# A change to a kernel

A Trainium2 kernel in raw Bass. Each change is traced through the code before it is run; then its result is given, and at the end why.

## The inputs

From the reference program:

~~~python
kernel_name = 'mk_perceiver_d1_seqx_r8_0be8db'
~~~

The reference program's inputs, by name, type and shape:

~~~text
x: float32 [1, 64, 512]
ctx_4096: float32 [1, 6272, 512]
L0_xattn_Wq: float32 [512, 4096]
L0_xattn_bq: float32 [4096]
L0_xattn_Wkv: float32 [512, 2048]
L0_xattn_bkv: float32 [2048]
L0_xattn_Wo: float32 [4096, 512]
L0_xattn_bo: float32 [512]
L0_attn_codes_attn: int32 [4, 512, 512]
L0_attn_scales_attn: float32 [4, 512, 8]
L0_attn_codes_gu: int32 [2, 1792, 512]
L0_attn_scales_gu: float32 [2, 1792, 8]
L0_attn_codes_down: int32 [512, 1792]
L0_attn_scales_down: float32 [512, 28]
L0_attn_lora_A_h: float32 [6, 16, 512]
L0_attn_lora_A_down: float32 [16, 1792]
L0_attn_lora_B_attn: float32 [4, 512, 16]
L0_attn_lora_B_gu: float32 [2, 1792, 16]
L0_attn_lora_B_down: float32 [512, 16]
L0_ffn_W_base: float32 [512, 512]
L0_ffn_b_base: float32 [512]
L0_ffn_enc0: float32 [32, 512]
L0_ffn_enc1: float32 [8, 512]
L0_ffn_coefs0: float32 [3, 512, 32]
L0_ffn_coefs1: float32 [3, 512, 8]
L0_ffn_mask0: bool [3, 512, 32]
L0_ffn_mask1: bool [3, 512, 8]
~~~

## The kernel

This version passes the check below. Parts that the changes do not touch are left out, as marked.

~~~python
from contextlib import ExitStack
import numpy as np
import concourse.bass as bass
from concourse import mybir
ALU = mybir.AluOpType
ACT = mybir.ActivationFunctionType
AX_X = mybir.AxisListType.X
F32 = mybir.dt.float32
F32R = mybir.dt.float32r
I32 = mybir.dt.int32
U16 = mybir.dt.uint16
U8 = mybir.dt.uint8
P = 128
HID = 512
KT = HID // P
TOK = 64
KEYS = 6272
D = 128
NKV = 8
G = 4
NH = NKV * G
ROWS = G * TOK
RT = ROWS // P
CT = 7
CHUNK = CT * P
NCH = KEYS // CHUNK
HALF = CHUNK // 2
SCALE = float(1.0 / np.sqrt(D))
FFN = 1792
FT = FFN // P
RANK = 16
R0, R1, NEXP = 32, 8, 3
RR = R0 + R1
QBLK = 64
# ... lines 35 to 38 left out
TW = 512
ATT_TILES = 4 * KT
GU_COLS = 2 * FFN // TW
GU_TILES = KT * GU_COLS
NT = ATT_TILES + GU_TILES + FT
EXTRA = NT - NCH * NKV
HW = TW // 2
PIECE = CHUNK // 4
PIECES = KT * (CHUNK // PIECE)
PAIR_PIECES = (5, 5, 5, 1)
EPS = 1e-5
LOWEST = -3.0e38
def split_matmuls(nc, out, hi, lo, rhi, rlo, start=True, stop=True):
    nc.tensor.matmul(out, hi, rhi, start=start, stop=False)
    nc.tensor.matmul(out, hi, rlo, start=False, stop=False)
    return nc.tensor.matmul(out, lo, rhi, start=False, stop=stop)
def wait_apart(eng, sem, value, passed):
    eng.wait_ge(sem, value)
    eng.sem_inc(passed, 1)
def perceiver_block(nc, x, x_t, ctx_t, wq, bq, wkv, bk, bv, wo, bo, codes, scales, lora_a, lora_a_down, lora_b,
                    lora_b_down, w_base, b_base, enc, coefs, mask, fourier, ident_in, out):
    with ExitStack() as top:
        def sem(name):
            return top.enter_context(nc.semaphore(name))
        def sb(stack, name, shape, dt):
            return stack.enter_context(nc.sbuf_tensor(name, shape, dt))
        def psum(stack, name, shape):
            return stack.enter_context(nc.psum_tensor(name, shape, F32))
        weights = nc.dram_tensor("expanded_weights", [NT - EXTRA, P, TW], F32).ap()
        four_dram = nc.dram_tensor("folded_fourier", [RR, HID], F32).ap()
        ident = sb(top, "ident", [P, P], F32)
        acc = sb(top, "acc", [P, NKV, RT, D], F32)
        denom = sb(top, "denom", [P, NKV, RT], F32)
        maxes = sb(top, "maxes", [P, NKV, RT, 3], F32)
        bv_sb = sb(top, "bv_sb", [P, NKV], F32)
        phase1 = ExitStack()
        wkv_hi = sb(phase1, "wkv_hi", [P, KT, 2 * NKV * D], F32R)
        wkv_lo = sb(phase1, "wkv_lo", [P, KT, 2 * NKV * D], F32R)
        q_hi = sb(phase1, "q_hi", [P, NKV, ROWS], F32R)
        q_lo = sb(phase1, "q_lo", [P, NKV, ROWS], F32R)
        bk_sb = sb(phase1, "bk_sb", [P, NKV], F32)
        even_hi = sb(phase1, "ctx_even_hi", [P, KT, CHUNK], F32R)
        even_lo = sb(phase1, "ctx_even_lo", [P, KT, CHUNK], F32R)
        prologue(nc, ctx_t, x, wq, bq, wkv, bk, bv, coefs, mask, fourier, ident_in, ident, acc, denom, maxes,
                 bv_sb, bk_sb, four_dram, wkv_hi, wkv_lo, q_hi, q_lo, even_hi, even_lo, sem, sb, psum)
        attention(nc, ctx_t, codes, scales, weights, ident, acc, denom, maxes, bk_sb,
                  wkv_hi, wkv_lo, q_hi, q_lo, even_hi, even_lo, sem, sb, psum)
        phase1.close()
        tail(nc, codes, scales, wo, bo, weights, lora_a, lora_a_down, lora_b, lora_b_down, w_base, b_base, enc, out,
             ident, x_t, acc, denom, bv_sb, four_dram, sem, sb, psum)
def prologue(nc, ctx_t, x, wq, bq, wkv, bk, bv, coefs, mask, fourier, ident_in, ident, acc, denom, maxes, bv_sb,
             bk_sb, four_dram, wkv_hi, wkv_lo, q_hi, q_lo, ctx_hi, ctx_lo, sem, sb, psum):
    STAGES = 3
    WQ_SLOTS = 3
    NG = NH // 8
    CTX_LOADS = KT // 2
    with ExitStack() as st:
        x_sb = sb(st, "x_in_sb", [TOK, HID], F32)
        w_four = sb(st, "w_four_out", [RR, HID], F32)
# ... lines 98 to 100 left out
        xt = sb(st, "xt0", [P, KT, TOK], F32)
# ... lines 102 to 129 left out
        LOADS = KT + CTX_LOADS
        block = st.enter_context(nc.Block())
        @block.sync
        def _(sp):
            sp.dma_start(x_sb[:], x).then_inc(x_in, 16)
            sp.dma_start(ident[:], ident_in).then_inc(x_in, 16)
            for dst, src in ((bq_sb, bq), (bk_sb, bk), (bv_sb, bv)):
                sp.dma_start(dst[:], src).then_inc(vecs_in, 16)
            for g in range(NG * 2):
                if g >= WQ_SLOTS:
                    sp.wait_ge(q_psum, g - WQ_SLOTS + 1)
                sp.dma_start(wq_sb[:, g % WQ_SLOTS], wq[:, :, g * TW:(g + 1) * TW]).then_inc(
                    wq_in[g % WQ_SLOTS], 16)
            sp.wait_ge(folded_out, 1)
            sp.dma_start(four_dram, w_four[:]).then_inc(four_stored, 16)
            sp.wait_ge(four_stored, 16)
        @block.scalar
        def _(act):
            def load(n):
                src, place, _, _ = staged(n)
                act.dma_start(place, src).then_inc(stage_in[n % STAGES], 16)
            for n in range(STAGES):
                load(n)
            act.wait_ge(var_ready, 1)
            nc.scalar.activation(mv[:, 3:4], mv[:, 2:3], ACT.Sqrt).then_inc(std_ready, 1)
            for n in range(LOADS):
                _, place, hi, _ = staged(n)
                act.wait_ge(stage_in[n % STAGES], 16 * (n // STAGES + 1))
                nc.scalar.activation(hi, place, ACT.Copy).then_inc(stage_rounded, 1)
                if n >= 1 and n - 1 + STAGES < LOADS:
                    act.wait_ge(stage_split, n)
                    load(n - 1 + STAGES)
        @block.gpsimd
        def _(pool):
            pool.dma_start(co[:], coefs).then_inc(coef_in, 16)
            pool.dma_start(mk[:], mask).then_inc(coef_in, 16)
            pool.dma_start(four[:], fourier).then_inc(coef_in, 16)
            nc.gpsimd.memset(acc[:], 0.0)
            nc.gpsimd.memset(denom[:], 0.0)
            nc.gpsimd.memset(maxes[:], LOWEST)
            pool.wait_ge(coef_in, 48)
            nc.gpsimd.tensor_copy(cm[:], mk[:]).then_inc(masked, 1)
            pool.wait_ge(masked, 1)
            nc.gpsimd.tensor_tensor(cm[:], cm[:], co[:], ALU.mult).then_inc(masked, 1)
            pool.wait_ge(masked, 2)
            nc.gpsimd.tensor_tensor(ws[:], cm[:, :, 0, :], cm[:, :, 1, :], ALU.add).then_inc(masked, 1)
            pool.wait_ge(masked, 3)
            nc.gpsimd.tensor_tensor(ws[:], ws[:], cm[:, :, 2, :], ALU.add).then_inc(summed, 1)
# ... lines 178 to 240 left out
def attention(nc, ctx_t, codes, scales, weights, ident, acc, denom, maxes, bk_sb,
              wkv_hi, wkv_lo, q_hi, q_lo, even_hi, even_lo, sem, sb, psum):
    with ExitStack() as st:
# ... lines 244 to 259 left out
        scale = sb(st, "scale", [P, TW], F32)
# ... lines 261 to 285 left out
        NB = NCH * NKV
        KV_USES = CT + 4
# ... lines 288 to 639 left out
            def take(b, bit, slot, other):
                return nc.vector.copy_predicated(leaf[:, b, slot, :], bit[:, b * HW:(b + 1) * HW], leaf[:, b, other, :])
# ... lines 642 to 658 left out
            def both_halves(n, *choices):
                for choose in choices:
                    for b in range(2):
                        choose(n, b)
# ... lines 663 to 704 left out
            both_halves(NB - 1, high_by_bit1, high_by_bit2, all_by_bit3)
            add_output(NB - 1, NKV - 1)
def tail(nc, codes, scales, wo, bo, weights, lora_a, lora_a_down, lora_b, lora_b_down, w_base, b_base, enc, out,
         ident, x_t, acc, denom, bv_sb, four_dram, sem, sb, psum):
    PAIRS = (NH + NT - EXTRA) // 2
    WB = 16
    XW = EXTRA * TW
    with ExitStack() as st:
        wring = sb(st, "wring", [P, WB, 2, TW], F32)
        o_n = sb(st, "o_n", [P, NKV, RT, D], F32)
        rden = sb(st, "rden", [P, NKV, RT], F32)
        ot = sb(st, "ot", [P, NKV, ROWS], F32)
        xt = sb(st, "xt", [P, KT, TOK], F32)
        xt_bo = sb(st, "xt_bo", [P, KT, TOK], F32)
        w_four = sb(st, "w_four", [RR, HID], F32)
        bo_sb = sb(st, "bo_sb", [P, KT], F32)
        bb_sb = sb(st, "bb_sb", [TOK, HID], F32)
        la = sb(st, "la", [P, KT, 6 * RANK], F32)
        lad = sb(st, "lad", [P, FT, RANK], F32)
        lb_qkv = sb(st, "lb_qkv", [3 * RANK, HID], F32)
        lb_o = sb(st, "lb_o", [RANK, HID], F32)
        lb_gu = sb(st, "lb_gu", [RANK, 2, FFN], F32)
        lb_d = sb(st, "lb_d", [RANK, HID], F32)
        wb = sb(st, "wb", [P, KT, HID], F32)
        en = sb(st, "en", [P, KT, RR], F32)
        xa_t = sb(st, "xa_t", [P, KT, TOK], F32)
        zt = sb(st, "zt", [P, KT, TOK], F32)
        at = sb(st, "at", [P, KT, TOK], F32)
        yt = sb(st, "yt", [P, KT, TOK], F32)
        y_xa = sb(st, "y_xa", [P, KT, TOK], F32)
        xb_t = sb(st, "xb_t", [P, KT, TOK], F32)
        z2t = sb(st, "z2t", [P, KT, TOK], F32)
        ht = sb(st, "ht", [P, FT, TOK], F32)
        gate = sb(st, "gate", [P, 2, 4, 2, TOK], F32)
        z = sb(st, "z", [TOK, HID], F32)
        z2 = sb(st, "z2", [TOK, HID], F32)
        res = sb(st, "res", [TOK, HID], F32)
        sums = sb(st, "sums", [TOK, HID], F32)
        e_qkv = sb(st, "e_qkv", [3 * RANK, TOK], F32)
        e_small = sb(st, "e_small", [RANK, 4, TOK], F32)
        e_f = sb(st, "e_f", [RR, TOK], F32)
# ... lines 746 to 750 left out
        x_bits = sb(st, "x_bits", [P, 4, XW], U16)
        x_base = sb(st, "x_base", [P, 8], F32)
        x_leaf = sb(st, "x_leaf", [P, 8, XW], F32)
        pa = psum(st, "pa", [P, KT, 512])
        pb = psum(st, "pb", [P, KT, 512])
        w_in = [sem(f"w_in{i}") for i in range(WB)]
        w_used, small_in, x_in = sem("w_used"), sem("small_in"), sem("extra_in")
        smalls = [(bo_sb[:], bo), (xt[:], x_t), (la[:], lora_a), (lb_qkv[:], lora_b[0:3 * RANK, 0:HID]),
                  (lb_o[:], lora_b[3 * RANK:4 * RANK, 0:HID]), (lb_gu[:, 0, :], lora_b[4 * RANK:5 * RANK, :]),
                  (lb_gu[:, 1, :], lora_b[5 * RANK:6 * RANK, :]), (lad[:], lora_a_down), (lb_d[:], lora_b_down),
                  (bb_sb[:], b_base.partition_broadcast(TOK)), (en[:], enc), (w_four[:], four_dram), (wb[:], w_base)]
        names = {}
        def step(name):
            if name not in names:
                names[name] = sem(name)
            return names[name]
        block = st.enter_context(nc.Block())
        @block.sync
        def _(sp):
            for n in range(PAIRS):
                if n >= WB:
                    sp.wait_ge(w_used, n - WB + 1)
                src = wo[2 * n:2 * n + 2] if 2 * n < NH else weights[2 * n - NH:2 * n - NH + 2]
                sp.dma_start(wring[:, n % WB], src.rearrange("t p c -> p t c")).then_inc(w_in[n % WB], 16)
            sp.wait_ge(step("final"), 1)
            sp.dma_start(out, res[:]).then_inc(step("stored"), 16)
            sp.wait_ge(step("stored"), 16)
        @block.gpsimd
        def _(pool):
            for e in range(EXTRA):
                tile = slice(e * TW, (e + 1) * TW)
                pool.dma_start(x_code[:, tile], codes[NT - EXTRA + e]).then_inc(x_in, 16)
                for b in range(2):
                    pool.dma_start(x_scale[b * QBLK:(b + 1) * QBLK, tile],
                                   scales[NT - EXTRA + e, b].partition_broadcast(QBLK)).then_inc(x_in, 16)
            for j in range(8):
                m = nc.gpsimd.memset(x_base[:, j:j + 1], NF4[2 * j])
            m.then_inc(step("leaf_bases"), 1)
            pool.wait_ge(x_in, 48 * EXTRA)
            nc.gpsimd.tensor_copy(x_code16[:], x_code[:]).then_inc(step("extra_narrow"), 1)
            pool.wait_ge(small_in, 16 * len(smalls))
            nc.gpsimd.tensor_tensor(xt_bo[:], xt[:], bo_sb[:].unsqueeze(2).broadcast_to([P, KT, TOK]),
                                    ALU.add).then_inc(step("xt_bo"), 1)
            pool.wait_ge(step("extra_chosen"), 1)
            nc.gpsimd.tensor_tensor(x_leaf[:, 1, :], x_leaf[:, 0, :], x_scale[:], ALU.mult).then_inc(
                step("extra_ready"), 1)
        @block.scalar
        def _(act):
            for dst, src in smalls:
                act.dma_start(dst, src).then_inc(small_in, 16)
            act.wait_ge(step("leaf_bases"), 1)
            act.wait_ge(step("extra_bits"), 1)
            for j in range(8):
                nc.scalar.activation(x_leaf[:, j, :], x_bits[:, 0, :], ACT.Identity, bias=x_base[:, j:j + 1],
                                     scale=NF4[2 * j + 1] - NF4[2 * j]).then_inc(step("extra_leaves"), 1)
            def root(n):
                act.wait_ge(step(f"variance{n}"), 1)
                nc.scalar.activation(mv[:, n, 3:4], mv[:, n, 2:3], ACT.Sqrt).then_inc(step(f"deviation{n}"), 1)
            root(0)
            for c in range(GU_COLS):
                act.wait_ge(step("gu_psum"), c + 1)
                if c >= 2:
                    act.wait_ge(step("h_ready"), c - 1)
                bank = pa if c % 2 else pb
                nc.scalar.activation(gate[:, c % 2, 0], bank[:, 0:2, 0:TOK], ACT.Exp, scale=-1.0).then_inc(
                    step("exp_gate"), 1)
            root(1)
        @block.vector
        def _(dve):
            nc.vector.reciprocal(rden[:], denom[:]).then_inc(step("reciprocals"), 1)
            dve.wait_ge(step("reciprocals"), 1)
            for h in range(NKV):
                for r in range(RT):
                    m = nc.vector.tensor_scalar(o_n[:, h, r, :], acc[:, h, r, :], rden[:, h, r:r + 1], None, ALU.mult)
                m.then_inc(step("divided"), 1)
            for h in range(NKV):
                dve.wait_ge(step("attn_turned"), h + 1)
                nc.vector.tensor_scalar(ot[:, h, :], pb[:, h % 2, 0:ROWS], bv_sb[:, h:h + 1], None,
                                        ALU.add).then_inc(step("attn_t"), 1)
            dve.wait_ge(step("extra_narrow"), 1)
            for bit in range(4):
                m = nc.vector.tensor_scalar(x_bits[:, bit, :], x_code16[:], 1 << bit, None, ALU.bitwise_and)
            m.then_inc(step("extra_bits"), 1)
            def take(bit, slot, other):
                return nc.vector.copy_predicated(x_leaf[:, slot, :], x_bits[:, bit, :], x_leaf[:, other, :])
            for j in range(0, 8, 2):
                dve.wait_ge(step("extra_leaves"), j + 2)
# ... lines 838 to 842 left out
            m.then_inc(step("by_bit2"), 1)
            dve.wait_ge(step("by_bit2"), 1)
            take(3, 0, 4).then_inc(step("extra_chosen"), 1)
            dve.wait_ge(step("xt_bo"), 1)
            dve.wait_ge(w_used, NH // 2)
            nc.vector.tensor_tensor(xa_t[:], pa[:, :, 0:TOK], xt_bo[:], ALU.add).then_inc(step("xa_t"), 1)
            def norm(n, rows, dst):
                dve.wait_ge(step(f"rows{n}"), 1)
                nc.vector.bn_stats(stats[:, n], rows).then_inc(step(f"moments{n}"), 1)
                dve.wait_ge(step(f"moments{n}"), 1)
                nc.vector.bn_aggr(mv[:, n, 0:2], stats[:, n]).then_inc(step(f"mean{n}"), 1)
                dve.wait_ge(step(f"mean{n}"), 1)
                nc.vector.tensor_scalar(mv[:, n, 2:3], mv[:, n, 1:2], EPS, None, ALU.add).then_inc(step(f"variance{n}"), 1)
                dve.wait_ge(step(f"deviation{n}"), 1)
                nc.vector.reciprocal(mv[:, n, 2:3], mv[:, n, 3:4]).then_inc(step(f"inverse{n}"), 1)
                dve.wait_ge(step(f"inverse{n}"), 1)
                nc.vector.tensor_scalar(dst, rows, mv[:, n, 0:1], mv[:, n, 2:3], ALU.subtract,
                                        ALU.mult).then_inc(step(f"normed{n}"), 1)
            def turned(name, dst, bank):
                dve.wait_ge(step(f"{name}_turned"), 1)
                nc.vector.tensor_copy(dst[:], bank[:, 0:KT * TOK].rearrange("p (k t) -> p k t", k=KT)).then_inc(
                    step(f"{name}_t"), 1)
            norm(0, pb[0:TOK, 2, :], z[:])
            turned("z", zt, pb[:, 3, :])
            dve.wait_ge(step("low_qkv"), 1)
            nc.vector.tensor_copy(e_qkv[:], pa[0:3 * RANK, 0, 0:TOK]).then_inc(step("e_qkv"), 1)
            dve.wait_ge(step("qkv_psum"), 1)
            nc.vector.tensor_scalar(at[:], pb[:, :, 0:TOK], 1.0 / 3.0, None, ALU.mult).then_inc(step("a_t"), 1)
            dve.wait_ge(step("low_o"), 1)
            nc.vector.tensor_copy(e_small[:, 0], pb[0:RANK, 0, 0:TOK]).then_inc(step("e_o"), 1)
            dve.wait_ge(step("o_psum_t"), 1)
            nc.vector.tensor_tensor(yt[:], pa[:, :, 0:TOK], zt[:], ALU.add).then_inc(step("y_t"), 1)
            for j in range(2):
                dve.wait_ge(step("low_gu"), j + 1)
                nc.vector.tensor_copy(e_small[:, 1 + j], pa[0:RANK, j, 0:TOK]).then_inc(step("e_gu"), 1)
            nc.vector.tensor_tensor(y_xa[:], yt[:], xa_t[:], ALU.add).then_inc(step("y_plus_xa"), 1)
            for c in range(GU_COLS):
                bank = pa if c % 2 else pb
                dve.wait_ge(step("exp_gate"), c + 1)
                nc.vector.tensor_scalar(gate[:, c % 2, 1], gate[:, c % 2, 0], 1.0, None, ALU.add).then_inc(
                    step("one_plus"), 1)
                dve.wait_ge(step("one_plus"), c + 1)
                nc.vector.reciprocal(gate[:, c % 2, 2], gate[:, c % 2, 1]).then_inc(step("sigmoid"), 1)
                dve.wait_ge(step("sigmoid"), c + 1)
                nc.vector.tensor_tensor(gate[:, c % 2, 3], gate[:, c % 2, 2], bank[:, 0:2, 0:TOK],
                                        ALU.mult).then_inc(step("silu"), 1)
                dve.wait_ge(step("silu"), c + 1)
                nc.vector.tensor_tensor(ht[:, 2 * c:2 * c + 2, :], gate[:, c % 2, 3], bank[:, 2:4, 0:TOK],
                                        ALU.mult).then_inc(step("h_ready"), 1)
            dve.wait_ge(step("low_d"), 1)
            nc.vector.tensor_copy(e_small[:, 3], pb[0:RANK, 0, 0:TOK]).then_inc(step("e_d"), 1)
            dve.wait_ge(step("y_plus_xa"), 1)
            dve.wait_ge(step("d_psum"), 1)
            nc.vector.tensor_tensor(xb_t[:], pa[:, :, 0:TOK], y_xa[:], ALU.add).then_inc(step("xb_t"), 1)
            norm(1, pb[0:TOK, 1, :], z2[:])
            nc.vector.tensor_tensor(sums[:], pb[0:TOK, 1, :], bb_sb[:], ALU.add).then_inc(step("with_bb"), 1)
            turned("z2", z2t, pb[:, 2, :])
            dve.wait_ge(step("low_f"), 1)
            nc.vector.tensor_copy(e_f[:], pb[0:RR, 3, 0:TOK]).then_inc(step("e_f"), 1)
            dve.wait_ge(step("f_psum"), 1)
            dve.wait_ge(step("with_bb"), 1)
            nc.vector.tensor_tensor(res[:], pa[0:TOK, 0, :], sums[:], ALU.add).then_inc(step("final"), 1)
        @block.tensor
        def _(pe):
            used = [0]
            def product(dst, w, rhs, start, stop=False):
                for o in range(KT):
                    m = nc.tensor.matmul(dst[:, o, 0:TOK], w[:, o * P:(o + 1) * P], rhs, start=start, stop=stop)
                return m
            def stream(dst, rhs, first, last=False):
                n = used[0]
                used[0] += 1
                pe.wait_ge(w_in[n % WB], 16 * (n // WB + 1))
                for j in range(2):
                    m = product(dst, wring[:, n % WB, j], rhs[j], first and j == 0, last and j == 1)
                m.then_inc(w_used, 1)
            def low_rank(dst, lb, e):
                for o in range(KT):
                    m = nc.tensor.matmul(dst[:, o, 0:TOK], lb[:, o * P:(o + 1) * P], e, start=False, stop=True)
                return m
            def to_rows(src, dst, name):
                for k in range(KT):
                    m = nc.tensor.transpose(dst[:, k * P:(k + 1) * P], src[:, k, :], ident[:])
                m.then_inc(step(name), 1)
            def turn(name, src, dst):
                for k in range(KT):
                    m = nc.tensor.transpose(dst[:, k * TOK:(k + 1) * TOK], src[:, k * P:(k + 1) * P],
                                            ident[0:TOK, 0:TOK])
                m.then_inc(step(f"{name}_turned"), 1)
            def into_rank(dst, lhs, rhs, name):
                for k in range(len(lhs)):
                    m = nc.tensor.matmul(dst, lhs[k], rhs[k], start=(k == 0), stop=(k == len(lhs) - 1))
                m.then_inc(step(name), 1)
            for h in range(NKV):
                pe.wait_ge(step("divided"), h + 1)
                if h >= 2:
                    pe.wait_ge(step("attn_t"), h - 1)
                for r in range(RT):
                    m = nc.tensor.transpose(pb[:, h % 2, r * P:(r + 1) * P], o_n[:, h, r, :], ident[:])
                m.then_inc(step("attn_turned"), 1)
            for n in range(NH // 2):
                h = 2 * n
                pe.wait_ge(step("attn_t"), h // G + 1)
                stream(pa, [ot[:, h // G, (h % G + j) * TOK:(h % G + j + 1) * TOK] for j in range(2)], n == 0,
                       n == NH // 2 - 1)
            pe.wait_ge(step("xa_t"), 1)
            to_rows(xa_t, pb[0:TOK, 2, :], "rows0")
            pe.wait_ge(step("normed0"), 1)
            turn("z", z, pb[:, 3, :])
            pe.wait_ge(small_in, 16 * len(smalls))
            pe.wait_ge(step("z_t"), 1)
            zts = [zt[:, k] for k in range(KT)]
            into_rank(pa[0:3 * RANK, 0, 0:TOK], [la[:, k, 0:3 * RANK] for k in range(KT)], zts, "low_qkv")
            for n in range(3 * KT // 2):
                k = 2 * n % KT
                stream(pb, zts[k:k + 2], n == 0)
            pe.wait_ge(step("e_qkv"), 1)
            low_rank(pb, lb_qkv, e_qkv[:]).then_inc(step("qkv_psum"), 1)
            pe.wait_ge(step("a_t"), 1)
            ats = [at[:, k] for k in range(KT)]
            into_rank(pb[0:RANK, 0, 0:TOK], [la[:, k, 3 * RANK:4 * RANK] for k in range(KT)], ats, "low_o")
            for n in range(KT // 2):
                stream(pa, ats[2 * n:2 * n + 2], n == 0)
            pe.wait_ge(step("e_o"), 1)
            low_rank(pa, lb_o, e_small[:, 0]).then_inc(step("o_psum_t"), 1)
            pe.wait_ge(step("y_t"), 1)
            yts = [yt[:, k] for k in range(KT)]
            for j in range(2):
                into_rank(pa[0:RANK, j, 0:TOK], [la[:, k, (4 + j) * RANK:(5 + j) * RANK] for k in range(KT)], yts,
                          "low_gu")
            for c in range(GU_COLS):
                bank = pa if c % 2 else pb
                if c >= 2:
                    pe.wait_ge(step("h_ready"), c - 1)
                if c == 1:
                    pe.wait_ge(step("e_gu"), 2)
                for n in range(KT // 2):
                    stream(bank, yts[2 * n:2 * n + 2], n == 0)
                pe.wait_ge(step("e_gu"), 2)
                for o in range(4):
                    j, blk = o // 2, 2 * c + o % 2
                    m = nc.tensor.matmul(bank[:, o, 0:TOK], lb_gu[:, j, blk * P:(blk + 1) * P], e_small[:, 1 + j],
                                         start=False, stop=True)
                m.then_inc(step("gu_psum"), 1)
            for n in range((FT - EXTRA) // 2):
                pe.wait_ge(step("h_ready"), max(n + 1, GU_COLS - 1))
                stream(pa, [ht[:, 2 * n + j] for j in range(2)], n == 0)
            pe.wait_ge(step("h_ready"), GU_COLS)
            into_rank(pb[0:RANK, 0, 0:TOK], [lad[:, t] for t in range(FT)], [ht[:, t] for t in range(FT)], "low_d")
            pe.wait_ge(step("extra_ready"), 1)
            for e in range(EXTRA):
                product(pa, x_leaf[:, 1, e * TW:(e + 1) * TW], ht[:, FT - EXTRA + e], False)
            pe.wait_ge(step("e_d"), 1)
            low_rank(pa, lb_d, e_small[:, 3]).then_inc(step("d_psum"), 1)
            pe.wait_ge(step("xb_t"), 1)
            to_rows(xb_t, pb[0:TOK, 1, :], "rows1")
            pe.wait_ge(step("normed1"), 1)
            turn("z2", z2, pb[:, 2, :])
            pe.wait_ge(step("z2_t"), 1)
            into_rank(pb[0:RR, 3, 0:TOK], [en[:, k] for k in range(KT)], [z2t[:, k] for k in range(KT)], "low_f")
            for k in range(KT):
                nc.tensor.matmul(pa[0:TOK, 0, :], z2t[:, k], wb[:, k], start=(k == 0), stop=False)
            pe.wait_ge(step("e_f"), 1)
            nc.tensor.matmul(pa[0:TOK, 0, :], e_f[:], w_four[:], start=False, stop=True).then_inc(step("f_psum"), 1)
def fourier_matrix(n):
    t = np.arange(n)
    rows = np.zeros((n, n))
# ... lines 1010 to 1015 left out
def kernel(**inputs):
# ... lines 1017 to 1021 left out
    def k_tiles(m):
        return m.reshape(-1, P, m.shape[1]).transpose(1, 0, 2)
# ... lines 1024 to 1029 left out
    def all_tiles(f, att, gate_up, down):
        both = gate_up.reshape(2, GU_COLS, TW // 2, -1).transpose(1, 0, 2, 3).reshape(GU_COLS, TW, -1)
        return _np.concatenate([f(m) for m in att] + [f(m) for m in both] + [f(down)])
    lb_gu = a["L0_attn_lora_B_gu"]
    lb = _np.zeros((6 * RANK, FFN), _np.float32)
# ... lines 1035 to 1039 left out
    mask = _np.concatenate([a["L0_ffn_mask0"], a["L0_ffn_mask1"]], 2)
    laid = {
        "x": a["x"].reshape(TOK, HID),
        "x_t": k_tiles(a["x"].reshape(TOK, HID).T),
        "ctx_t": a["ctx_4096"].reshape(NCH, CHUNK, KT, P).transpose(0, 2, 3, 1),
        "wq": k_tiles(a["L0_xattn_Wq"]),
        "bq": a["L0_xattn_bq"].reshape(NH, D).T,
        "wkv": k_tiles(a["L0_xattn_Wkv"]),
        "bk": a["L0_xattn_bkv"][:NKV * D].reshape(NKV, D).T,
        "bv": a["L0_xattn_bkv"][NKV * D:].reshape(NKV, D).T,
        "wo": a["L0_xattn_Wo"].reshape(NH, D, HID),
        "bo": a["L0_xattn_bo"].reshape(KT, P).T,
        "codes": all_tiles(weight_tiles, a["L0_attn_codes_attn"], a["L0_attn_codes_gu"], a["L0_attn_codes_down"]),
        "scales": all_tiles(scale_tiles, a["L0_attn_scales_attn"], a["L0_attn_scales_gu"], a["L0_attn_scales_down"]),
        "lora_a": k_tiles(a["L0_attn_lora_A_h"].reshape(6 * RANK, HID).T),
        "lora_a_down": k_tiles(a["L0_attn_lora_A_down"].T),
# ... lines 1056 to 1067 left out
    for name, m in laid.items():
        m = _np.ascontiguousarray(m)
        arrays[f"in_{name}"] = m
        args.append(nc.dram_tensor(f"in_{name}", m.shape, _mybir.dt.from_np(m.dtype), kind="ExternalInput").ap())
    args.append(nc.dram_tensor("out_x", (TOK, HID), _mybir.dt.float32, kind="ExternalOutput").ap())
# ... lines 1073 to 1076 left out
~~~

## The check

Each version is built for the chip and then run in the instruction-level simulator with its race detector on. The run must end, and the outputs must be finite and agree with the reference within bounds. A version can fail by a data race, a semaphore race, a deadlock, NaN or inf, wrong values, a read of memory that it has not written, or a refusal by the build. The simulator fills memory that was never written with NaN and refuses most reads of bytes that still belong to an earlier tile.

## Change 1, to the kernel above

~~~diff
--- before.py
+++ after.py
@@ -55,7 +55,7 @@
 def wait_apart(eng, sem, value, passed):
     eng.wait_ge(sem, value)
     eng.sem_inc(passed, 1)
-def perceiver_block(nc, x, x_t, ctx_t, wq, bq, wkv, bk, bv, wo, bo, codes, scales, lora_a, lora_a_down, lora_b,
+def perceiver_block(nc, x, ctx_t, wq, bq, wkv, bk, bv, wo, bo, codes, scales, lora_a, lora_a_down, lora_b,
                     lora_b_down, w_base, b_base, enc, coefs, mask, fourier, ident_in, out):
     with ExitStack() as top:
         def sem(name):
@@ -85,7 +85,7 @@
                   wkv_hi, wkv_lo, q_hi, q_lo, even_hi, even_lo, sem, sb, psum)
         phase1.close()
         tail(nc, codes, scales, wo, bo, weights, lora_a, lora_a_down, lora_b, lora_b_down, w_base, b_base, enc, out,
-             ident, x_t, acc, denom, bv_sb, four_dram, sem, sb, psum)
+             ident, x, acc, denom, bv_sb, four_dram, sem, sb, psum)
 def prologue(nc, ctx_t, x, wq, bq, wkv, bk, bv, coefs, mask, fourier, ident_in, ident, acc, denom, maxes, bv_sb,
              bk_sb, four_dram, wkv_hi, wkv_lo, q_hi, q_lo, ctx_hi, ctx_lo, sem, sb, psum):
     STAGES = 3
@@ -705,19 +705,18 @@
             both_halves(NB - 1, high_by_bit1, high_by_bit2, all_by_bit3)
             add_output(NB - 1, NKV - 1)
 def tail(nc, codes, scales, wo, bo, weights, lora_a, lora_a_down, lora_b, lora_b_down, w_base, b_base, enc, out,
-         ident, x_t, acc, denom, bv_sb, four_dram, sem, sb, psum):
+         ident, x, acc, denom, bv_sb, four_dram, sem, sb, psum):
     PAIRS = (NH + NT - EXTRA) // 2
-    WB = 16
+    WB = 13
     XW = EXTRA * TW
     with ExitStack() as st:
         wring = sb(st, "wring", [P, WB, 2, TW], F32)
-        o_n = sb(st, "o_n", [P, NKV, RT, D], F32)
         rden = sb(st, "rden", [P, NKV, RT], F32)
         ot = sb(st, "ot", [P, NKV, ROWS], F32)
-        xt = sb(st, "xt", [P, KT, TOK], F32)
-        xt_bo = sb(st, "xt_bo", [P, KT, TOK], F32)
+        x_sb = sb(st, "x_sb", [TOK, HID], F32)
+        x_bo = sb(st, "x_bo", [TOK, HID], F32)
         w_four = sb(st, "w_four", [RR, HID], F32)
-        bo_sb = sb(st, "bo_sb", [P, KT], F32)
+        bo_sb = sb(st, "bo_sb", [TOK, HID], F32)
         bb_sb = sb(st, "bb_sb", [TOK, HID], F32)
         la = sb(st, "la", [P, KT, 6 * RANK], F32)
         lad = sb(st, "lad", [P, FT, RANK], F32)
@@ -727,19 +726,22 @@
         lb_d = sb(st, "lb_d", [RANK, HID], F32)
         wb = sb(st, "wb", [P, KT, HID], F32)
         en = sb(st, "en", [P, KT, RR], F32)
-        xa_t = sb(st, "xa_t", [P, KT, TOK], F32)
+        qkv_sum = sb(st, "qkv_sum", [P, KT, TW], F32)
+        xa = sb(st, "xa", [TOK, HID], F32)
+        z = sb(st, "z", [TOK, HID], F32)
+        av = sb(st, "av", [TOK, HID], F32)
+        y = sb(st, "y", [TOK, HID], F32)
+        y_xa = sb(st, "y_xa", [TOK, HID], F32)
+        xb = sb(st, "xb", [TOK, HID], F32)
+        z2 = sb(st, "z2", [TOK, HID], F32)
+        sums = sb(st, "sums", [TOK, HID], F32)
+        res = sb(st, "res", [TOK, HID], F32)
         zt = sb(st, "zt", [P, KT, TOK], F32)
         at = sb(st, "at", [P, KT, TOK], F32)
         yt = sb(st, "yt", [P, KT, TOK], F32)
-        y_xa = sb(st, "y_xa", [P, KT, TOK], F32)
-        xb_t = sb(st, "xb_t", [P, KT, TOK], F32)
         z2t = sb(st, "z2t", [P, KT, TOK], F32)
+        gate = sb(st, "gate", [TOK, 2, 5, 2 * P], F32)
         ht = sb(st, "ht", [P, FT, TOK], F32)
-        gate = sb(st, "gate", [P, 2, 4, 2, TOK], F32)
-        z = sb(st, "z", [TOK, HID], F32)
-        z2 = sb(st, "z2", [TOK, HID], F32)
-        res = sb(st, "res", [TOK, HID], F32)
-        sums = sb(st, "sums", [TOK, HID], F32)
         e_qkv = sb(st, "e_qkv", [3 * RANK, TOK], F32)
         e_small = sb(st, "e_small", [RANK, 4, TOK], F32)
         e_f = sb(st, "e_f", [RR, TOK], F32)
@@ -751,11 +753,12 @@
         x_bits = sb(st, "x_bits", [P, 4, XW], U16)
         x_base = sb(st, "x_base", [P, 8], F32)
         x_leaf = sb(st, "x_leaf", [P, 8, XW], F32)
-        pa = psum(st, "pa", [P, KT, 512])
-        pb = psum(st, "pb", [P, KT, 512])
+        pb = [psum(st, f"pb{i}", [P, 512]) for i in range(8)]
+        WO_BANK, TURN_BANK, RANK_BANK, QKV_BANK, DOWN_BANK = 2, 3, 4, 5, 7
+        GU_BANKS = (5, 6)
         w_in = [sem(f"w_in{i}") for i in range(WB)]
         w_used, small_in, x_in = sem("w_used"), sem("small_in"), sem("extra_in")
-        smalls = [(bo_sb[:], bo), (xt[:], x_t), (la[:], lora_a), (lb_qkv[:], lora_b[0:3 * RANK, 0:HID]),
+        smalls = [(bo_sb[:], bo.partition_broadcast(TOK)), (x_sb[:], x), (la[:], lora_a), (lb_qkv[:], lora_b[0:3 * RANK, 0:HID]),
                   (lb_o[:], lora_b[3 * RANK:4 * RANK, 0:HID]), (lb_gu[:, 0, :], lora_b[4 * RANK:5 * RANK, :]),
                   (lb_gu[:, 1, :], lora_b[5 * RANK:6 * RANK, :]), (lad[:], lora_a_down), (lb_d[:], lora_b_down),
                   (bb_sb[:], b_base.partition_broadcast(TOK)), (en[:], enc), (w_four[:], four_dram), (wb[:], w_base)]
@@ -789,8 +792,7 @@
             pool.wait_ge(x_in, 48 * EXTRA)
             nc.gpsimd.tensor_copy(x_code16[:], x_code[:]).then_inc(step("extra_narrow"), 1)
             pool.wait_ge(small_in, 16 * len(smalls))
-            nc.gpsimd.tensor_tensor(xt_bo[:], xt[:], bo_sb[:].unsqueeze(2).broadcast_to([P, KT, TOK]),
-                                    ALU.add).then_inc(step("xt_bo"), 1)
+            nc.gpsimd.tensor_tensor(x_bo[:], x_sb[:], bo_sb[:], ALU.add).then_inc(step("x_bo"), 1)
             pool.wait_ge(step("extra_chosen"), 1)
             nc.gpsimd.tensor_tensor(x_leaf[:, 1, :], x_leaf[:, 0, :], x_scale[:], ALU.mult).then_inc(
                 step("extra_ready"), 1)
@@ -810,10 +812,9 @@
             for c in range(GU_COLS):
                 act.wait_ge(step("gu_psum"), c + 1)
                 if c >= 2:
-                    act.wait_ge(step("h_ready"), c - 1)
-                bank = pa if c % 2 else pb
-                nc.scalar.activation(gate[:, c % 2, 0], bank[:, 0:2, 0:TOK], ACT.Exp, scale=-1.0).then_inc(
-                    step("exp_gate"), 1)
+                    act.wait_ge(step("one_plus"), c - 1)
+                nc.scalar.activation(gate[:, c % 2, 0], pb[GU_BANKS[c % 2]][0:TOK, 0:2 * P], ACT.Exp,
+                                     scale=-1.0).then_inc(step("exp_gate"), 1)
             root(1)
         @block.vector
         def _(dve):
@@ -821,16 +822,30 @@
             dve.wait_ge(step("reciprocals"), 1)
             for h in range(NKV):
                 for r in range(RT):
-                    m = nc.vector.tensor_scalar(o_n[:, h, r, :], acc[:, h, r, :], rden[:, h, r:r + 1], None, ALU.mult)
+                    m = nc.vector.tensor_scalar(acc[:, h, r, :], acc[:, h, r, :], rden[:, h, r:r + 1], None, ALU.mult)
                 m.then_inc(step("divided"), 1)
             for h in range(NKV):
                 dve.wait_ge(step("attn_turned"), h + 1)
-                nc.vector.tensor_scalar(ot[:, h, :], pb[:, h % 2, 0:ROWS], bv_sb[:, h:h + 1], None,
+                nc.vector.tensor_scalar(ot[:, h, :], pb[h % 2][:, 0:ROWS], bv_sb[:, h:h + 1], None,
                                         ALU.add).then_inc(step("attn_t"), 1)
             dve.wait_ge(step("extra_narrow"), 1)
             for bit in range(4):
                 m = nc.vector.tensor_scalar(x_bits[:, bit, :], x_code16[:], 1 << bit, None, ALU.bitwise_and)
             m.then_inc(step("extra_bits"), 1)
+            half = KT // 2
+            for n in range(half):
+                pairs = [NH // 2 + j * half + n for j in range(3)]
+                for p in pairs[:2]:
+                    dve.wait_ge(w_in[p % WB], 16 * (p // WB + 1))
+                dst = qkv_sum[:, 2 * n:2 * n + 2]
+                nc.vector.tensor_tensor(dst, wring[:, pairs[0] % WB], wring[:, pairs[1] % WB], ALU.add).then_inc(
+                    step("q_k_summed"), 1)
+            for n in range(half):
+                p = NH // 2 + 2 * half + n
+                dst = qkv_sum[:, 2 * n:2 * n + 2]
+                dve.wait_ge(step("q_k_summed"), n + 1)
+                dve.wait_ge(w_in[p % WB], 16 * (p // WB + 1))
+                nc.vector.tensor_tensor(dst, dst, wring[:, p % WB], ALU.add).then_inc(step("qkv_summed"), 1)
             def take(bit, slot, other):
                 return nc.vector.copy_predicated(x_leaf[:, slot, :], x_bits[:, bit, :], x_leaf[:, other, :])
             for j in range(0, 8, 2):
@@ -843,9 +858,9 @@
             m.then_inc(step("by_bit2"), 1)
             dve.wait_ge(step("by_bit2"), 1)
             take(3, 0, 4).then_inc(step("extra_chosen"), 1)
-            dve.wait_ge(step("xt_bo"), 1)
+            dve.wait_ge(step("x_bo"), 1)
             dve.wait_ge(w_used, NH // 2)
-            nc.vector.tensor_tensor(xa_t[:], pa[:, :, 0:TOK], xt_bo[:], ALU.add).then_inc(step("xa_t"), 1)
+            nc.vector.tensor_tensor(xa[:], pb[WO_BANK][0:TOK, :], x_bo[:], ALU.add).then_inc(step("rows0"), 1)
             def norm(n, rows, dst):
                 dve.wait_ge(step(f"rows{n}"), 1)
                 nc.vector.bn_stats(stats[:, n], rows).then_inc(step(f"moments{n}"), 1)
@@ -862,68 +877,69 @@
                 dve.wait_ge(step(f"{name}_turned"), 1)
                 nc.vector.tensor_copy(dst[:], bank[:, 0:KT * TOK].rearrange("p (k t) -> p k t", k=KT)).then_inc(
                     step(f"{name}_t"), 1)
-            norm(0, pb[0:TOK, 2, :], z[:])
-            turned("z", zt, pb[:, 3, :])
+            norm(0, xa[:], z[:])
+            turned("z", zt, pb[TURN_BANK])
             dve.wait_ge(step("low_qkv"), 1)
-            nc.vector.tensor_copy(e_qkv[:], pa[0:3 * RANK, 0, 0:TOK]).then_inc(step("e_qkv"), 1)
+            nc.vector.tensor_copy(e_qkv[:], pb[RANK_BANK][0:3 * RANK, 0:TOK]).then_inc(step("e_qkv"), 1)
             dve.wait_ge(step("qkv_psum"), 1)
-            nc.vector.tensor_scalar(at[:], pb[:, :, 0:TOK], 1.0 / 3.0, None, ALU.mult).then_inc(step("a_t"), 1)
+            nc.vector.tensor_scalar(av[:], pb[QKV_BANK][0:TOK, :], 1.0 / 3.0, None, ALU.mult).then_inc(step("av"), 1)
+            turned("a", at, pb[TURN_BANK])
             dve.wait_ge(step("low_o"), 1)
-            nc.vector.tensor_copy(e_small[:, 0], pb[0:RANK, 0, 0:TOK]).then_inc(step("e_o"), 1)
+            nc.vector.tensor_copy(e_small[:, 0], pb[RANK_BANK][0:RANK, 0:TOK]).then_inc(step("e_o"), 1)
             dve.wait_ge(step("o_psum_t"), 1)
-            nc.vector.tensor_tensor(yt[:], pa[:, :, 0:TOK], zt[:], ALU.add).then_inc(step("y_t"), 1)
-            for j in range(2):
-                dve.wait_ge(step("low_gu"), j + 1)
-                nc.vector.tensor_copy(e_small[:, 1 + j], pa[0:RANK, j, 0:TOK]).then_inc(step("e_gu"), 1)
-            nc.vector.tensor_tensor(y_xa[:], yt[:], xa_t[:], ALU.add).then_inc(step("y_plus_xa"), 1)
+            nc.vector.tensor_tensor(y[:], pb[WO_BANK][0:TOK, :], z[:], ALU.add).then_inc(step("y"), 1)
+            turned("y", yt, pb[TURN_BANK])
+            dve.wait_ge(step("low_gu"), 2)
+            nc.vector.tensor_copy(e_small[:, 1:3], pb[RANK_BANK][0:RANK, 0:2 * TOK].rearrange(
+                "p (j t) -> p j t", j=2)).then_inc(step("e_gu"), 1)
+            nc.vector.tensor_tensor(y_xa[:], y[:], xa[:], ALU.add).then_inc(step("y_plus_xa"), 1)
+            def gated_t(c):
+                dve.wait_ge(step("h_turned"), c + 1)
+                nc.vector.tensor_copy(ht[:, 2 * c:2 * c + 2, :],
+                                      pb[c % 2][:, 0:2 * TOK].rearrange("p (k t) -> p k t", k=2)).then_inc(
+                    step("h_t"), 1)
             for c in range(GU_COLS):
-                bank = pa if c % 2 else pb
+                bank = pb[GU_BANKS[c % 2]]
                 dve.wait_ge(step("exp_gate"), c + 1)
                 nc.vector.tensor_scalar(gate[:, c % 2, 1], gate[:, c % 2, 0], 1.0, None, ALU.add).then_inc(
                     step("one_plus"), 1)
                 dve.wait_ge(step("one_plus"), c + 1)
                 nc.vector.reciprocal(gate[:, c % 2, 2], gate[:, c % 2, 1]).then_inc(step("sigmoid"), 1)
                 dve.wait_ge(step("sigmoid"), c + 1)
-                nc.vector.tensor_tensor(gate[:, c % 2, 3], gate[:, c % 2, 2], bank[:, 0:2, 0:TOK],
+                nc.vector.tensor_tensor(gate[:, c % 2, 3], gate[:, c % 2, 2], bank[0:TOK, 0:2 * P],
                                         ALU.mult).then_inc(step("silu"), 1)
                 dve.wait_ge(step("silu"), c + 1)
-                nc.vector.tensor_tensor(ht[:, 2 * c:2 * c + 2, :], gate[:, c % 2, 3], bank[:, 2:4, 0:TOK],
+                if c >= 2:
+                    dve.wait_ge(step("h_turned"), c - 1)
+                nc.vector.tensor_tensor(gate[:, c % 2, 4], gate[:, c % 2, 3], bank[0:TOK, 2 * P:4 * P],
                                         ALU.mult).then_inc(step("h_ready"), 1)
+                if c >= 1:
+                    gated_t(c - 1)
+            gated_t(GU_COLS - 1)
             dve.wait_ge(step("low_d"), 1)
-            nc.vector.tensor_copy(e_small[:, 3], pb[0:RANK, 0, 0:TOK]).then_inc(step("e_d"), 1)
+            nc.vector.tensor_copy(e_small[:, 3], pb[RANK_BANK][0:RANK, 0:TOK]).then_inc(step("e_d"), 1)
             dve.wait_ge(step("y_plus_xa"), 1)
             dve.wait_ge(step("d_psum"), 1)
-            nc.vector.tensor_tensor(xb_t[:], pa[:, :, 0:TOK], y_xa[:], ALU.add).then_inc(step("xb_t"), 1)
-            norm(1, pb[0:TOK, 1, :], z2[:])
-            nc.vector.tensor_tensor(sums[:], pb[0:TOK, 1, :], bb_sb[:], ALU.add).then_inc(step("with_bb"), 1)
-            turned("z2", z2t, pb[:, 2, :])
+            nc.vector.tensor_tensor(xb[:], pb[DOWN_BANK][0:TOK, :], y_xa[:], ALU.add).then_inc(step("rows1"), 1)
+            norm(1, xb[:], z2[:])
+            nc.vector.tensor_tensor(sums[:], xb[:], bb_sb[:], ALU.add).then_inc(step("with_bb"), 1)
+            turned("z2", z2t, pb[TURN_BANK])
             dve.wait_ge(step("low_f"), 1)
-            nc.vector.tensor_copy(e_f[:], pb[0:RR, 3, 0:TOK]).then_inc(step("e_f"), 1)
+            nc.vector.tensor_copy(e_f[:], pb[RANK_BANK][0:RR, 0:TOK]).then_inc(step("e_f"), 1)
             dve.wait_ge(step("f_psum"), 1)
             dve.wait_ge(step("with_bb"), 1)
-            nc.vector.tensor_tensor(res[:], pa[0:TOK, 0, :], sums[:], ALU.add).then_inc(step("final"), 1)
+            nc.vector.tensor_tensor(res[:], pb[WO_BANK][0:TOK, :], sums[:], ALU.add).then_inc(step("final"), 1)
         @block.tensor
         def _(pe):
             used = [0]
-            def product(dst, w, rhs, start, stop=False):
-                for o in range(KT):
-                    m = nc.tensor.matmul(dst[:, o, 0:TOK], w[:, o * P:(o + 1) * P], rhs, start=start, stop=stop)
-                return m
-            def stream(dst, rhs, first, last=False):
+            def stream(dst, lhs, first, last=False):
                 n = used[0]
                 used[0] += 1
                 pe.wait_ge(w_in[n % WB], 16 * (n // WB + 1))
                 for j in range(2):
-                    m = product(dst, wring[:, n % WB, j], rhs[j], first and j == 0, last and j == 1)
+                    m = nc.tensor.matmul(dst, lhs[j], wring[:, n % WB, j], start=(first and j == 0),
+                                         stop=(last and j == 1))
                 m.then_inc(w_used, 1)
-            def low_rank(dst, lb, e):
-                for o in range(KT):
-                    m = nc.tensor.matmul(dst[:, o, 0:TOK], lb[:, o * P:(o + 1) * P], e, start=False, stop=True)
-                return m
-            def to_rows(src, dst, name):
-                for k in range(KT):
-                    m = nc.tensor.transpose(dst[:, k * P:(k + 1) * P], src[:, k, :], ident[:])
-                m.then_inc(step(name), 1)
             def turn(name, src, dst):
                 for k in range(KT):
                     m = nc.tensor.transpose(dst[:, k * TOK:(k + 1) * TOK], src[:, k * P:(k + 1) * P],
@@ -933,77 +949,93 @@
                 for k in range(len(lhs)):
                     m = nc.tensor.matmul(dst, lhs[k], rhs[k], start=(k == 0), stop=(k == len(lhs) - 1))
                 m.then_inc(step(name), 1)
+            wo_psum, qkv_psum = pb[WO_BANK][0:TOK, :], pb[QKV_BANK][0:TOK, :]
+            down_psum = pb[DOWN_BANK][0:TOK, :]
             for h in range(NKV):
                 pe.wait_ge(step("divided"), h + 1)
                 if h >= 2:
                     pe.wait_ge(step("attn_t"), h - 1)
                 for r in range(RT):
-                    m = nc.tensor.transpose(pb[:, h % 2, r * P:(r + 1) * P], o_n[:, h, r, :], ident[:])
+                    m = nc.tensor.transpose(pb[h % 2][:, r * P:(r + 1) * P], acc[:, h, r, :], ident[:])
                 m.then_inc(step("attn_turned"), 1)
             for n in range(NH // 2):
                 h = 2 * n
                 pe.wait_ge(step("attn_t"), h // G + 1)
-                stream(pa, [ot[:, h // G, (h % G + j) * TOK:(h % G + j + 1) * TOK] for j in range(2)], n == 0,
+                stream(wo_psum, [ot[:, h // G, (h % G + j) * TOK:(h % G + j + 1) * TOK] for j in range(2)], n == 0,
                        n == NH // 2 - 1)
-            pe.wait_ge(step("xa_t"), 1)
-            to_rows(xa_t, pb[0:TOK, 2, :], "rows0")
+            pe.wait_ge(step("qkv_summed"), KT // 2)
+            used[0] += 3 * KT // 2
+            pe.sem_inc(w_used, 3 * KT // 2)
             pe.wait_ge(step("normed0"), 1)
-            turn("z", z, pb[:, 3, :])
+            turn("z", z, pb[TURN_BANK])
             pe.wait_ge(small_in, 16 * len(smalls))
             pe.wait_ge(step("z_t"), 1)
-            zts = [zt[:, k] for k in range(KT)]
-            into_rank(pa[0:3 * RANK, 0, 0:TOK], [la[:, k, 0:3 * RANK] for k in range(KT)], zts, "low_qkv")
-            for n in range(3 * KT // 2):
-                k = 2 * n % KT
-                stream(pb, zts[k:k + 2], n == 0)
+            into_rank(pb[RANK_BANK][0:3 * RANK, 0:TOK], [la[:, k, 0:3 * RANK] for k in range(KT)],
+                      [zt[:, k] for k in range(KT)], "low_qkv")
+            for k in range(KT):
+                nc.tensor.matmul(qkv_psum, zt[:, k], qkv_sum[:, k], start=(k == 0), stop=False)
             pe.wait_ge(step("e_qkv"), 1)
-            low_rank(pb, lb_qkv, e_qkv[:]).then_inc(step("qkv_psum"), 1)
+            nc.tensor.matmul(qkv_psum, e_qkv[:], lb_qkv[:], start=False, stop=True).then_inc(step("qkv_psum"), 1)
+            pe.wait_ge(step("av"), 1)
+            turn("a", av, pb[TURN_BANK])
             pe.wait_ge(step("a_t"), 1)
-            ats = [at[:, k] for k in range(KT)]
-            into_rank(pb[0:RANK, 0, 0:TOK], [la[:, k, 3 * RANK:4 * RANK] for k in range(KT)], ats, "low_o")
+            into_rank(pb[RANK_BANK][0:RANK, 0:TOK], [la[:, k, 3 * RANK:4 * RANK] for k in range(KT)],
+                      [at[:, k] for k in range(KT)], "low_o")
             for n in range(KT // 2):
-                stream(pa, ats[2 * n:2 * n + 2], n == 0)
+                stream(wo_psum, [at[:, 2 * n + j] for j in range(2)], n == 0)
             pe.wait_ge(step("e_o"), 1)
-            low_rank(pa, lb_o, e_small[:, 0]).then_inc(step("o_psum_t"), 1)
+            nc.tensor.matmul(wo_psum, e_small[:, 0], lb_o[:], start=False, stop=True).then_inc(step("o_psum_t"), 1)
+            pe.wait_ge(step("y"), 1)
+            turn("y", y, pb[TURN_BANK])
             pe.wait_ge(step("y_t"), 1)
             yts = [yt[:, k] for k in range(KT)]
             for j in range(2):
-                into_rank(pa[0:RANK, j, 0:TOK], [la[:, k, (4 + j) * RANK:(5 + j) * RANK] for k in range(KT)], yts,
-                          "low_gu")
+                into_rank(pb[RANK_BANK][0:RANK, j * TOK:(j + 1) * TOK],
+                          [la[:, k, (4 + j) * RANK:(5 + j) * RANK] for k in range(KT)], yts, "low_gu")
+            def turn_gated(c):
+                pe.wait_ge(step("h_ready"), c + 1)
+                if c >= 2:
+                    pe.wait_ge(step("h_t"), c - 1)
+                for j in range(2):
+                    m = nc.tensor.transpose(pb[c % 2][:, j * TOK:(j + 1) * TOK], gate[:, c % 2, 4, j * P:(j + 1) * P],
+                                            ident[0:TOK, 0:TOK])
+                m.then_inc(step("h_turned"), 1)
             for c in range(GU_COLS):
-                bank = pa if c % 2 else pb
+                bank = pb[GU_BANKS[c % 2]]
                 if c >= 2:
                     pe.wait_ge(step("h_ready"), c - 1)
-                if c == 1:
-                    pe.wait_ge(step("e_gu"), 2)
                 for n in range(KT // 2):
-                    stream(bank, yts[2 * n:2 * n + 2], n == 0)
-                pe.wait_ge(step("e_gu"), 2)
-                for o in range(4):
-                    j, blk = o // 2, 2 * c + o % 2
-                    m = nc.tensor.matmul(bank[:, o, 0:TOK], lb_gu[:, j, blk * P:(blk + 1) * P], e_small[:, 1 + j],
-                                         start=False, stop=True)
+                    stream(bank[0:TOK, :], yts[2 * n:2 * n + 2], n == 0)
+                pe.wait_ge(step("e_gu"), 1)
+                for j in range(2):
+                    m = nc.tensor.matmul(bank[0:TOK, j * 2 * P:(j + 1) * 2 * P], e_small[:, 1 + j],
+                                         lb_gu[:, j, c * 2 * P:(c + 1) * 2 * P], start=False, stop=(j == 1))
                 m.then_inc(step("gu_psum"), 1)
+                if c >= 1:
+                    turn_gated(c - 1)
             for n in range((FT - EXTRA) // 2):
-                pe.wait_ge(step("h_ready"), max(n + 1, GU_COLS - 1))
-                stream(pa, [ht[:, 2 * n + j] for j in range(2)], n == 0)
-            pe.wait_ge(step("h_ready"), GU_COLS)
-            into_rank(pb[0:RANK, 0, 0:TOK], [lad[:, t] for t in range(FT)], [ht[:, t] for t in range(FT)], "low_d")
+                pe.wait_ge(step("h_t"), n + 1)
+                stream(down_psum, [ht[:, 2 * n + j] for j in range(2)], n == 0)
+                if n == 0:
+                    turn_gated(GU_COLS - 1)
+            pe.wait_ge(step("h_t"), GU_COLS)
+            into_rank(pb[RANK_BANK][0:RANK, 0:TOK], [lad[:, t] for t in range(FT)], [ht[:, t] for t in range(FT)],
+                      "low_d")
             pe.wait_ge(step("extra_ready"), 1)
             for e in range(EXTRA):
-                product(pa, x_leaf[:, 1, e * TW:(e + 1) * TW], ht[:, FT - EXTRA + e], False)
+                nc.tensor.matmul(down_psum, ht[:, FT - EXTRA + e], x_leaf[:, 1, e * TW:(e + 1) * TW], start=False,
+                                 stop=False)
             pe.wait_ge(step("e_d"), 1)
-            low_rank(pa, lb_d, e_small[:, 3]).then_inc(step("d_psum"), 1)
-            pe.wait_ge(step("xb_t"), 1)
-            to_rows(xb_t, pb[0:TOK, 1, :], "rows1")
+            nc.tensor.matmul(down_psum, e_small[:, 3], lb_d[:], start=False, stop=True).then_inc(step("d_psum"), 1)
             pe.wait_ge(step("normed1"), 1)
-            turn("z2", z2, pb[:, 2, :])
+            turn("z2", z2, pb[TURN_BANK])
             pe.wait_ge(step("z2_t"), 1)
-            into_rank(pb[0:RR, 3, 0:TOK], [en[:, k] for k in range(KT)], [z2t[:, k] for k in range(KT)], "low_f")
+            into_rank(pb[RANK_BANK][0:RR, 0:TOK], [en[:, k] for k in range(KT)], [z2t[:, k] for k in range(KT)],
+                      "low_f")
             for k in range(KT):
-                nc.tensor.matmul(pa[0:TOK, 0, :], z2t[:, k], wb[:, k], start=(k == 0), stop=False)
+                nc.tensor.matmul(wo_psum, z2t[:, k], wb[:, k], start=(k == 0), stop=False)
             pe.wait_ge(step("e_f"), 1)
-            nc.tensor.matmul(pa[0:TOK, 0, :], e_f[:], w_four[:], start=False, stop=True).then_inc(step("f_psum"), 1)
+            nc.tensor.matmul(wo_psum, e_f[:], w_four[:], start=False, stop=True).then_inc(step("f_psum"), 1)
 def fourier_matrix(n):
     t = np.arange(n)
     rows = np.zeros((n, n))
@@ -1040,7 +1072,6 @@
     mask = _np.concatenate([a["L0_ffn_mask0"], a["L0_ffn_mask1"]], 2)
     laid = {
         "x": a["x"].reshape(TOK, HID),
-        "x_t": k_tiles(a["x"].reshape(TOK, HID).T),
         "ctx_t": a["ctx_4096"].reshape(NCH, CHUNK, KT, P).transpose(0, 2, 3, 1),
         "wq": k_tiles(a["L0_xattn_Wq"]),
         "bq": a["L0_xattn_bq"].reshape(NH, D).T,
@@ -1048,7 +1079,7 @@
         "bk": a["L0_xattn_bkv"][:NKV * D].reshape(NKV, D).T,
         "bv": a["L0_xattn_bkv"][NKV * D:].reshape(NKV, D).T,
         "wo": a["L0_xattn_Wo"].reshape(NH, D, HID),
-        "bo": a["L0_xattn_bo"].reshape(KT, P).T,
+        "bo": a["L0_xattn_bo"],
         "codes": all_tiles(weight_tiles, a["L0_attn_codes_attn"], a["L0_attn_codes_gu"], a["L0_attn_codes_down"]),
         "scales": all_tiles(scale_tiles, a["L0_attn_scales_attn"], a["L0_attn_scales_gu"], a["L0_attn_scales_down"]),
         "lora_a": k_tiles(a["L0_attn_lora_A_h"].reshape(6 * RANK, HID).T),
~~~

### Trace

1. Hunks in diff order.
- The signature, call and input dictionary drop `x_t`. `tail` takes `x`, and `bo` becomes a flat vector.
- `WB` goes from 16 to 13. `o_n` goes away, and `acc` is divided in place.
- Row-form buffers `x_sb, x_bo, xa, av, y, xb` appear, with `qkv_sum` and a larger `gate`.
- PSUM becomes eight one-bank tensors `pb[0..7]`, with named banks 2, 3, 4, 5, 7 and `GU_BANKS` 5 and 6.
- Pool writes `x_bo`. ACT reads `pb[5/6]` and waits on `one_plus`.
- DVE sums wring pairs into `qkv_sum`, using `q_k_summed` and `qkv_summed`. It adds `gated_t`, and `rows0`/`rows1` are now its increments.
- PE loses `product`, `low_rank` and `to_rows`. It gains `pe.sem_inc(w_used, 3 * KT // 2)`, `turn("a")`, `turn("y")` and `turn_gated`.

2. Constants. RT=2, GU_COLS=7, NT=16+28+14=58, NCH*NKV=56, EXTRA=2, XW=1024, PAIRS=(32+56)/2=44. The streams total 16 (wo), 6 (skipped qkv), 2 (o), 14 (gate/up) and 6 (down), which is 44. The count agrees.

3. Does SBUF fit? In the tail, bytes per partition:
- wring 53248, rden 64, ot 8192, and five 2048-byte row buffers 10240: 71744.
- la 1536, lad 896, lb_qkv, lb_o and lb_d 6144, lb_gu 14336: 94656.
- wb 8192, en 640, qkv_sum 8192: 111680.
- Nine row buffers 18432, four transposed 4096, gate 10240, ht 3584, e buffers 1536: 149568.
- x_bits 8192, x_base 32, x_leaf 32768: 190560.

The left-out declarations hold code, code16 and scale, by their use about 10240, plus small statistics: about 200.9 thousand. The top buffers add 8992, giving about 209.9 thousand against about 212,800. The exact sum rests on unseen lines, but about 3 KB remains. PSUM is 8 × 2 KiB, exactly the eight banks.

4. Are the new operands legal and the values right? `stream` has a [128,64] stationary operand, a [128,512] moving one and a [64,512] output in one bank. Pairs 16,17 / 18,19 / 20,21 hold q, k, v. For n=0 `pairs` is [16,18,20], and for n=1 it is [17,19,21]. The sum with z equals the three products. The gate/up tile has gate in columns 0–255 and up in 256–511, matching `bank[0:TOK, 0:2 * P]` and the `lb_gu` slice `c*256`. The `laid` order x, ctx_t, wq matches the new signature. Values agree.

5. Does PSUM accumulation hold? In bank 4, `low_gu` j=0 writes columns 0–63 and finishes. Then j=1 starts with columns 64–127 and clears only bits, so j=0's data stays. In GU bank c, the first stream starts over 512 columns and both low-rank matmuls add to set bits. The down bank starts at n=0 and all later matmuls add. Sound.

6. Bank reuse. Bank 3: z, a, y and z2 turns are each preceded by PE waiting for the preceding `_t`. Bank 4: `e_qkv`, `e_o`, `e_gu` and `e_d` are each waited on by PE before the next rank product. Bank 5: `av` is waited on before GU c=0. Banks 0 and 1: PE waits `attn_t` 8 at n=15 (30//4+1). Closed for these.

7. Gate loop. ACT at c=2 waits `one_plus` 1, so `gate[:,0,0]` has been read. DVE at c=2 waits `h_turned` 1 before overwriting `gate[:,0,4]`. PE at c=2 waits `h_ready` 1 before overwriting bank 5. At the end DVE c=6 raises `h_ready` to 7, `gated_t(5)` needs `h_turned` 6 from PE's c=6 trip, and PE's down n=0 needs `h_t` 1, then `turn_gated(6)` needs `h_ready` 7 and `h_t` 5. `turn_gated(6)` gives `h_turned` 7, met by `gated_t(6)`. No cycle.

8. Ring against DVE's new reads. DVE waits `w_in[3]` ≥ 32 for pair 16 and so on to `w_in[8]` ≥ 32 for pair 21. Pair 21's load needs `w_used` ≥ 21-13+1 = 9, which PE reaches using `attn_t`, issued earlier on DVE. So no deadlock. Slot 3 is reloaded by pair 29, which needs `w_used` ≥ 17. Sixteen streams alone give 16, so PE's extra increment is required, and that follows `qkv_summed` ≥ 2. DVE's reads are protected. In-place sums wait for `q_k_summed` n+1.

9. The extra increment itself. PE issues streams 0..15, each `m.then_inc(w_used, 1)` on completion, then `pe.wait_ge(step("qkv_summed"), KT // 2)` and `pe.sem_inc(w_used, 3 * KT // 2)`. Is the +6 ordered after streams 9..15? The Trainium skill's PSUM page says sequencer-only instructions, semaphore operations among them, wait only for prior instructions to be dispatched, not completed. `qkv_summed` proves only pair 21 loaded, hence `w_used` reached 9. Nothing in the wait proves streams 9 to 15 complete. TensorE's queue is 64 deep and each stream has two matmuls, so 14 matmuls can be in flight.

10. Who can be fooled? With ten streams complete, `w_used` = 10+6 = 16. DVE's `dve.wait_ge(w_used, NH // 2)` is then met, and `xa` reads bank 2 while streams 10–15 still write it. SP for n=25 waits 13 and reloads slot 12 (pair 12), though stream 12 may be unread. The removed code had PE wait `xa_t` after stream 15 before any further `w_used` increment. That wait is gone. DVE passes no other wait for stream 15: `extra_chosen` and `x_bo` come from DVE and Pool, and `attn_t` precedes the streams. So the wait for 16 can be met by sixteen matmul increments, or by ten of them with the +6. Those are different increments with no order between them.

11. Other same-engine dependences. `y` is read in `y_xa` after `y_turned`, which follows PE's wait on `y`. `xa` waits `rows0` in `norm`. `xb` waits `rows1`. `z` is read after `normed0` has passed through PE. `acc` is read by PE after `divided`. All closed.

12. Weighing. Space, shapes, values, ring order and the gate handshake close. The one open item is the sequencer's +6 on `w_used`, which mixes with completion increments still pending. It makes the waits for `NH // 2` and for SP's slots ambiguous. It is first a semaphore race, with a data race on bank 2 or a ring slot as its consequence. In a typical timing the streams may be done, and a detector that orders PE's own instructions would accept it, so a pass stays quite possible. The forecast is a semaphore race on `w_used`.

Verdict before the run: it fails with a semaphore race (chance of passing: 40 in 100).

### Result

The version failed with a semaphore race.

~~~text
SemaphoreRace: PE (I-12983) increments semaphore 169:w_used from 16 to 22 and is not ordered after SP (I-12576)'s wait for it >= 10, which can be met by PE (I-12957) (incremented it to 10) and also by this update: on hardware the wait may pass after either.
~~~

## Trying a fix

Steps 9 and 10 found it: I-12983 is the `pe.sem_inc` taking `w_used` from 16 to 22; I-12576 is SP's wait for 10 before pair 22, counting the tenth stream, I-12957. The repair must order the addition after all sixteen stream completions, which also protects DVE's wait.

~~~diff
--- before.py
+++ after.py
@@ -966,4 +966,5 @@
             pe.wait_ge(step("qkv_summed"), KT // 2)
             used[0] += 3 * KT // 2
+            pe.wait_ge(w_used, NH // 2)
             pe.sem_inc(w_used, 3 * KT // 2)
             pe.wait_ge(step("normed0"), 1)
~~~

PE's wait for 16 puts all counted completions before the addition, so every wait for at most 16 is safe. Waits for 17 to 22 count the addition itself, and later streams are issued behind it. The new wait closes no cycle: pair 15 needs only `w_used` 3, and DVE's sums need only 9. No space is added. A hidden second fault or the left-out SBUF lines remain the small risk. Chance of passing: 88 in 100.

The patched version passed the check.

The patch cures the fault and holds back none of PE's printed work: its next work, `turn("z", ...)`, already stood behind `normed0`, which follows DVE's wait for the same 16. On SP, pairs 29 to 34 can now load only after the sixteen streams, though the slots of pairs 16 to 21 are free after the sums. The run showed no second fault; the patched version was not run on a chip. The other printed `sem_inc`, in `wait_apart`, serves left-out lines.

## Why change 1 failed

The rule comes from the message, and the Trainium skill's PSUM page explains it: a semaphore operation on the sequencer waits only for earlier instructions to be dispatched, while an increment attached to a matmul fires on its completion. In the first kernel, `w_used` had only stream completions. With nine complete, the +6 gives 15, and SP may reload slot 9 before stream 9 has read it. A chip could be harmed this way (not run).

The trace in hindsight. The forecast was right, and by the real cause. Step 9 decided it, and step 10 named both victims.

Step 8 is false in "so PE's extra increment is required". Without it, the streams before stream k (22 or later) give k-6 increments, while loading pair k needs k-12. The waits would only be met later; the highest, for pair 43, is 31 of 38 increments. Pair 29 would need 17, which stream 22 gives, and that stream is issued behind `qkv_summed`. So the "must" before the patch is too strong: by the printed code, leaving out the `sem_inc` and keeping `used[0] += 3 * KT // 2` would also remove the race (not run).

Step 12's doubt about the detector is settled: it does not treat the sequencer's increment as following the matmuls' completions. In the patched version a wait on their count supplies that order. Step 3's 10240 bytes rested on left-out declarations.

To carry over. When a change replaces matmul completion increments on a shared counter by one `sem_inc` from the same engine, find the highest count that the waits before it prove. A wait above that count that was meant for the matmuls before the `sem_inc` can be met too early, unless an explicit drain stands between those matmuls and the `sem_inc`, or the `sem_inc` is ordered after that wait itself.
